# A change to a kernel

A Trainium2 kernel in raw Bass. Each change is traced through the code before it is run; then its result is given, and at the end why.

## The inputs

From the reference program:

~~~python
kernel_name = 'mk_conv_preact_d4_conv_nchw192_6d5073'
~~~

The reference program's inputs, by name, type and shape:

~~~text
x: float32 [2, 192, 96, 96]
L0_conv_w_reduce: float32 [180, 192]
L0_conv_b_reduce: float32 [180]
L0_conv_w_offset: float32 [360, 180]
L0_conv_b_offset: float32 [360]
L0_conv_w_dcnw: float32 [180, 180, 3, 3]
L0_conv_b_dcnw: float32 [180]
L0_conv_w_dcnh: float32 [180, 180, 3, 3]
L0_conv_b_dcnh: float32 [180]
L0_conv_w_expand: float32 [192, 180]
L0_conv_b_expand: float32 [192]
L0_conv_w_attn: float32 [2, 180]
L0_conv_b_attn: float32 [2]
L1_conv_merge_w: float32 [192, 192, 1, 1]
L1_conv_merge_b: float32 [192]
L2_conv_Wk: float32 [192, 192]
L2_conv_Wv: float32 [192, 192]
L2_conv_Wr: float32 [192, 192]
L2_conv_Wo: float32 [192, 192]
L2_conv_ln_g: float32 [192]
L2_conv_ln_b: float32 [192]
L2_conv_w_decay: float32 [192]
L2_conv_u: float32 [192]
L3_conv_W_in: float32 [768, 192]
L3_conv_conv_w: float32 [384, 1, 4]
L3_conv_conv_b: float32 [384]
L3_conv_W_x: float32 [44, 384]
L3_conv_W_dt: float32 [384, 12]
L3_conv_b_dt: float32 [384]
L3_conv_A_log: float32 [384, 16]
L3_conv_D: float32 [384]
L3_conv_W_out: float32 [192, 384]
~~~

## The kernel

This version passes the check below. Parts that the changes do not touch are left out, as marked.

~~~python
import numpy as np
import concourse.bass as bass
from concourse import mybir
from concourse.alu_op_type import AluOpType as ALU
from contextlib import ExitStack
F32 = mybir.dt.float32
I32 = mybir.dt.int32
ACT = mybir.ActivationFunctionType
AX = mybir.AxisListType
DS = bass.DynSlice
B, C, CM, H, W = 2, 192, 180, 96, 96
HW = H * W
NG, TAPS, CG = 10, 9, 18
NT = HW // 128
WIN = 8
# ... lines 16 to 23 left out
HM = CM // 2
class Phase:
# ... lines 26 to 36 left out
    def sb(self, shape, dt=F32):
        return self.ctx.enter_context(self.nc.sbuf_tensor(self._name("t"), shape, dt))
    def ps(self, shape):
        return self.ctx.enter_context(self.nc.psum_tensor(self._name("p"), shape, F32))
    def sem(self):
        return self.ctx.enter_context(self.nc.semaphore(self._name("s")))
    def sems(self, n):
        return [self.sem() for _ in range(n)]
    def tick(self, eng, sem):
        if self.cell is None:
            self.cell = self.sb([1, 16])
        self.turn = (self.turn + 1) % 16
        eng.memset(self.cell[:, self.turn:self.turn + 1], 0.0).then_inc(sem, 1)
# ... lines 50 to 57 left out
def group_norm_terms(nc, k, ST, nseg, GN):
    with Phase(nc, k.fresh("gn")) as p:
# ... lines 60 to 63 left out
        V = p.sb([HC, 4])
# ... lines 65 to 67 left out
        with p.block() as blk:
            @blk.vector
            def _(e):
# ... lines 71 to 80 left out
                e.tensor_tensor(Q[:, :], D[:, :], MV[:, :, 1], ALU.add).then_inc(s_q, 1)
                e.wait_ge(s_var, 1).then_inc(s_var, -1)
                e.tensor_scalar(V[:, :], PV[:, 0:4], EPS, None, ALU.add).then_inc(s_e, 1)
                e.wait_ge(s_sd, 1).then_inc(s_sd, -1)
                e.reciprocal(GN[:, :, 0], V[:, :]).then_inc(s_v, 1)
# ... lines 86 to 95 left out
            def _(e):
                e.wait_ge(s_e, 1).then_inc(s_e, -1)
                e.activation(V[:, :], V[:, :], ACT.Sqrt).then_inc(s_sd, 1)
def load_constants(nc, k):
    with Phase(nc, "cst") as p:
        s = p.sem()
        with p.block() as blk:
            @blk.sync
            def _(e):
                n = 0
                for dst, src in k.const_loads:
                    e.dma_start(dst, src).then_inc(s, 16)
                    n += 16
                e.wait_ge(s, n).then_inc(s, -n)
def first_norm_and_projections(nc, k):
# ... lines 111 to 113 left out
    with Phase(nc, "in") as p:
        X = p.sb([HC, 4, HW])
        ST = p.sb([HC, 4, 18, 6])
        GN = p.sb([HC, 4, 2])
# ... lines 118 to 135 left out
        BR = p.sb([HM, 2])
        BO = p.sb([HM, 4])
# ... lines 138 to 161 left out
        with p.block() as blk:
            @blk.sync
            def _(e):
                for dst, src in ((WR[:, :, :], k.d["w_reduceT"].rearrange("(k p) o -> p k o", p=HC)),
# ... lines 166 to 168 left out
                    e.dma_start(dst, src).then_inc(s_w, 16)
                e.wait_ge(s_w, 96).then_inc(s_w, -96)
                for s in s_wr:
                    e.sem_inc(s, 1)
                e.wait_ge(s_z, 1).then_inc(s_z, -1)
                for b in range(B):
                    for r0 in (0, PADT + H, PADT + H + 4):
                        e.dma_start(k.d["xrT"][b, r0:r0 + 4].rearrange("r p c -> p r c"), Z[:, :, :]).then_inc(s_zs, 16)
                for c, (b, r) in enumerate(chunks):
# ... lines 178 to 182 left out
                    for conv in range(2):
                        e.dma_start(k.d["sxd"][b, 3 * r:3 * r + 3, conv].rearrange("i k x -> k i x"),
                                    SX[:, q, conv, :].rearrange("k (i x) -> k i x", i=3)).then_inc(s_sx[q], 16)
# ... lines 186 to 190 left out
            def _(e):
                def norm(c):
                    b, r = chunks[c]
                    for ch in range(2):
                        e.activation(XN[:, c % 2, ch, :], X[:, 2 * b + ch, r * NP:(r + 1) * NP], ACT.Identity,
                                     bias=GN[:, 2 * b + ch, 1:2], scale=GN[:, 2 * b + ch, 0:1]).then_inc(s_xn, 1)
                e.wait_ge(s_wr[0], 1).then_inc(s_wr[0], -1)
                norm(0)
                for c in range(N):
# ... lines 200 to 202 left out
                    for h in range(2):
                        e.activation(XR[:, c % 2, h, :], PB[:, h, 0:NP], ACT.Identity,
                                     bias=BR[:, h:h + 1]).then_inc(s_xr, 1)
                    e.wait_ge(s_cy, 1).then_inc(s_cy, -1)
                    for h in range(2):
                        e.activation(SY[:, c % 2, h, :], PC[:, 2 + h, 0:NP], ACT.Identity,
                                     bias=BO[:, 2 + h:3 + h]).then_inc(s_sy, 1)
            @blk.tensor
            def _(e):
# ... lines 212 to 218 left out
                def offsets(c, tiles, sem):
# ... lines 220 to 223 left out
                    ins.then_inc(sem, 1)
                def turn(src, sem):
                    e.wait_ge(s_pt, 1).then_inc(s_pt, -1)
                    for r in range(RC):
                        for h in range(2):
                            o = (r % 2) * CM + h * HM
                            ins = e.transpose(PT[:, r // 2, o:o + HM], src[:, h, r * W:(r + 1) * W],
                                              k.ident[0:HM, 0:HM])
                    ins.then_inc(sem, 1)
# ... lines 233 to 244 left out
                for i in range(2):
                    ins = e.transpose(PT[0:1, i, 0:W], MX[:, i:i + 1], k.ident[0:W, 0:W])
                ins.then_inc(s_mt, 1)
            @blk.vector
            def _(e):
                e.memset(Z[:, :, :], 0.0).then_inc(s_z, 1)
                for q in range(2):
                    e.sem_inc(s_st1[q], 16)
                    e.sem_inc(s_sx[q], 32)
                    e.sem_inc(s_st2[q], 16)
                e.sem_inc(s_pt, 1)
                e.wait_ge(s_wr[2], 1).then_inc(s_wr[2], -1)
                for i in range(2):
                    e.tensor_tensor(BO[:, i:i + 1], BO[:, i:i + 1], KX[:, :], ALU.add).then_inc(s_v, 1)
                e.wait_ge(s_v, 2).then_inc(s_v, -2)
                for c in range(N):
# ... lines 261 to 263 left out
                    e.tensor_copy(XT[:, q, :].rearrange("p (u v) -> p u v", u=2), PTv).then_inc(s_pt, 1)
                    e.wait_ge(s_sx[q], 32).then_inc(s_sx[q], -32)
                    e.wait_ge(s_cx, 1).then_inc(s_cx, -1)
                    for h in range(2):
                        ins = e.scalar_tensor_tensor(out=SX[:, q, h, :], in0=PC[:, h, 0:NP], scalar=BO[:, h:h + 1],
                                                     in1=PXR[:, :], op0=ALU.add, op1=ALU.add)
# ... lines 270 to 272 left out
                    e.tensor_reduce(MM[:, 0, c:c + 1], PTv, AX.XY, ALU.max)
                    e.tensor_reduce(MM[:, 1, c:c + 1], PTv, AX.XY, ALU.min)
                    e.tensor_copy(OY[:, q, :].rearrange("p (u v) -> p u v", u=2), PTv).then_inc(s_o2, 1)
                    p.tick(e, s_pt)
                e.wait_ge(s_pt, 1).then_inc(s_pt, -1)
                e.tensor_reduce(MX[:, 0:1], MM[:, 0, :], AX.X, ALU.max)
                e.tensor_reduce(MX[:, 1:2], MM[:, 1, :], AX.X, ALU.min).then_inc(s_m, 1)
                e.wait_ge(s_mt, 1).then_inc(s_mt, -1)
                e.tensor_reduce(FL[:, 0:1], PT[0:1, 0, 0:W], AX.X, ALU.max).then_inc(s_v, 1)
                e.tensor_reduce(FL[:, 1:2], PT[0:1, 1, 0:W], AX.X, ALU.min).then_inc(s_v, 1)
                e.wait_ge(s_v, 2).then_inc(s_v, -2)
                e.tensor_scalar(FL[:, 2:3], FL[:, 0:1], FAR, None, ALU.is_gt).then_inc(s_v, 1)
                e.tensor_scalar(FL[:, 3:4], FL[:, 1:2], -FAR, None, ALU.is_lt).then_inc(s_v, 1)
                e.wait_ge(s_v, 2).then_inc(s_v, -2)
                e.tensor_tensor(FL[:, 2:3], FL[:, 2:3], FL[:, 3:4], ALU.max).then_inc(s_v, 1)
                e.wait_ge(s_v, 1).then_inc(s_v, -1)
                for i, (m, a) in enumerate(((NWIN - 1.0, 1.0), (-1.0, 1.0), (2.0, 0.0), (float(NT * NWIN), 0.0))):
                    e.tensor_scalar(FL[:, 4 + i:5 + i], FL[:, 2:3], m, a, ALU.mult, ALU.add).then_inc(s_v, 1)
                e.wait_ge(s_v, 4).then_inc(s_v, -4)
                e.tensor_copy(k.FLAG[:, :], FL[:, 4:8]).then_inc(s_v, 1)
                e.wait_ge(s_v, 1).then_inc(s_v, -1)
                for q in range(2):
                    e.wait_ge(s_st1[q], 16).then_inc(s_st1[q], -16)
                    e.wait_ge(s_sx[q], 32).then_inc(s_sx[q], -32)
                    e.wait_ge(s_st2[q], 16).then_inc(s_st2[q], -16)
def sample_and_convolve(nc, k):
    NB = 2 * NG
# ... lines 300 to 306 stand in the diff
    pieces.append(range(LEN * (NG - 1) // 128, NCK))
    with Phase(nc, "dc") as p:
# ... lines 309 to 320 stand in the diff
        FT = p.sb([HM, 2, 4, 128])
        QX = p.sb([W, 1])
# ... lines 323 to 332 stand in the diff
            nw = e.value_load(k.FLAG[0:1, 0:1], min_val=1, max_val=NWIN)
            for b in range(B):
                for y2 in range(NT // NRB):
                    with e.Fori(0, nw) as w:
                        body(b, y2, w)
        with p.block() as blk:
            @blk.sync
            def _(e):
                e.dma_start(WD[:, :, :, :], k.d["w_dcn"]).then_inc(s_w, 16)
                e.dma_start(QX[:, :], k.d["c_qx"]).then_inc(s_w, 16)
# ... lines 343 to 349 stand in the diff
                def tile_load(i, b, first):
                    e.dma_start(XW[:, i % 2, :, :], k.d["xrT"][b, DS(first, WIN + 2)].rearrange("r p c -> p r c"))\
# ... lines 352 to 368 stand in the diff
                        first = e.snap(near * (y + ((y * 43) >> 7)) + w * WIN + s0)
# ... lines 370 to 442 stand in the diff
            def _(e):
                e.wait_ge(s_wr[1], 1).then_inc(s_wr[1], -1)
                def sample(m):
                    i, j, g = m // NB % 2, m % NB, m % NG
                    if j == 0:
                        e.wait_ge(s_xw[i], 16).then_inc(s_xw[i], -16)
                    e.wait_ge(s_hx, 1).then_inc(s_hx, -1)
# ... lines 450 to 456 stand in the diff
                def turn_sum(i, conv):
                    for h in range(2):
# ... lines 459 to 485 stand in the diff
                                           WD[0:o, c, conv, :], start=(c == 0), stop=(c == NCK - 1),
                                           skip_group_check=True)
# ... lines 488 to 515 stand in the diff
                e.sem_inc(s_hyf, 2)
                e.sem_inc(s_ff, 1)
# ... lines 518 to 537 stand in the diff
                        e.wait_ge(s_hy, 1).then_inc(s_hy, -1)
                    e.wait_ge(s_t, 1).then_inc(s_t, -1)
                    hy = HY[:, i, :, :].rearrange("p c r -> p (c r)")[:, j * 72:(j + 1) * 72]
                    e.tensor_tensor(
                        Zt[:, n % 4, :].rearrange("p (b m i) -> p b m i", b=3, i=CG),
                        PT[n % 2][:, :, 0:432].rearrange("p b (m i) -> p b m i", i=CG),
                        hy.rearrange("p (b m) -> p b m", b=3).unsqueeze(3).to_broadcast([128, 3, 24, CG]),
# ... lines 545 to 585 stand in the diff
                e.wait_ge(s_hy, 1).then_inc(s_hy, -1)
def mix_and_expand(nc, k):
    RC = 4
    NP = RC * W
    NCH = H // RC
    N = B * NCH
    RF, RG, RO = 6, 3, 4
    with Phase(nc, "mx") as p:
        FB = p.sb([HM, RF, 3, 4, 128])
        XI = p.sb([HC, RF, 2, NP])
        XO = p.sb([HC, RO, 2, NP])
        G0 = p.sb([HM, RG, 2, NP])
        G1 = p.sb([HM, RG, 2, NP])
        WE = p.sb([HM, 2, C])
        BE = p.sb([HC, 2])
        BD = p.sb([HM, 4])
        WA = p.sb([HM, 2, 2])
        BA = p.sb([1, 2])
        ON = p.sb([1, HM])
        O1 = p.sb([128, 1])
        MN = p.sb([HM, B, 4])
        FA = p.sb([HM, B, 2])
        L = p.sb([1, B, 2])
        LM = p.sb([1, B])
        AT = p.sb([HM, B, 2])
        BB = p.sb([HM, B, 2])
        PL = p.ps([HM, 512])
        PE = [p.ps([HC, 2, 512]) for _ in range(3)]
        (s_w, s_o1, s_mean, s_v, s_fa, s_l, s_lx, s_ex, s_at, s_ab, s_bb, s_g0, s_g1, s_pe, s_xo, s_bn) = p.sems(16)
        s_fb = p.sems(RF)
        s_xi = p.sems(RF)
        s_st = p.sems(RO)
        with p.block() as blk:
            @blk.sync
            def _(e):
                for dst, src in ((WE[:, :, :], k.d["w_expT"].rearrange("(h p) o -> p h o", p=HM)), (BE[:, :], k.d["b_expT"]),
                                 (BD[:, :], k.d["b_dcnT"]), (WA[:, :, :], k.d["w_attnT"].rearrange("(h p) o -> p h o", p=HM)),
                                 (BA[:, :], k.d["b_attn"]), (ON[:, :], k.d["c_ones"][0:1, 0:HM])):
                    e.dma_start(dst, src).then_inc(s_w, 16)
                def load(c):
                    b, r, q = c // NCH, c % NCH, c % RF
                    r0 = 1 + b * NT + 3 * r
# ... lines 628 to 630 left out
                    e.dma_start(FB[:, q, :, :, :], k.d["fd"][r0:r0 + 3].rearrange("y c (h p) x -> p y (c h) x", p=HM))\
# ... lines 632 to 637 left out
            def _(e):
# ... lines 639 to 641 left out
                def store(c):
                    b, r, q = c // NCH, c % NCH, c % RO
                    e.wait_ge(s_bn, c + 1)
                    e.dma_start(k.d["x1"][b, :, :, r * NP:(r + 1) * NP].rearrange("h p n -> p h n"), XO[:, q, :, :])\
                        .then_inc(s_st[q], 16)
                for c in range(N):
# ... lines 648 to 651 left out
                    for h in range(2):
                        ins = e.activation(G0[:, q, h, :].rearrange("p (y x) -> p y x", x=128), FB[:, c % RF, :, h, :],
                                           ACT.Identity, bias=BB[:, b, h:h + 1], scale=AT[:, b, 1:2])
# ... lines 655 to 659 left out
                for q in range(RO):
                    e.wait_ge(s_st[q], 16 * (N // RO))
            @blk.tensor
            def _(e):
                e.wait_ge(s_o1, 1)
                for b in range(B):
# ... lines 666 to 669 left out
                e.wait_ge(s_w, 96)
                e.wait_ge(s_fa, 1)
                for b in range(B):
# ... lines 673 to 677 left out
                e.matmul(PL[:, 16:20], ON[:, :], L[:, :, :], start=True, stop=True).then_inc(s_ab, 1)
# ... lines 679 to 689 left out
            def _(e):
# ... lines 691 to 696 left out
                e.wait_ge(s_w, 96)
                e.wait_ge(s_mean, 1)
                chained(e.scalar_tensor_tensor(out=MN[:, :, :], in0=PL[:, 0:8].rearrange("p (b i) -> p b i", b=B),
                                               scalar=1.0 / HW, in1=BD[:, :].unsqueeze(1).to_broadcast([HM, B, 4]),
                                               op0=ALU.mult, op1=ALU.add))
                e.tensor_tensor(FA[:, :, :], MN[:, :, 0:2], MN[:, :, 2:4], ALU.add).then_inc(s_fa, 1)
                e.wait_ge(s_l, 1)
                chained(e.tensor_tensor(L[:, :, :], PL[0:1, 8:12].rearrange("p (b i) -> p b i", b=B),
                                        BA[:, :].unsqueeze(1).to_broadcast([1, B, 2]), ALU.add))
                chained(e.tensor_reduce(LM[:, :], L[:, :, :], AX.X, ALU.max))
                e.tensor_tensor(L[:, :, :], L[:, :, :], LM[:, :].unsqueeze(2).to_broadcast([1, B, 2]), ALU.subtract)\
                    .then_inc(s_lx, 1)
                e.wait_ge(s_ex, 1)
                chained(e.tensor_reduce(LM[:, :], L[:, :, :], AX.X, ALU.add))
                chained(e.reciprocal(LM[:, :], LM[:, :]))
                e.tensor_tensor(L[:, :, :], L[:, :, :], LM[:, :].unsqueeze(2).to_broadcast([1, B, 2]), ALU.mult)\
                    .then_inc(s_at, 1)
                e.wait_ge(s_ab, 1)
                chained(e.tensor_copy(AT[:, :, :], PL[:, 16:20].rearrange("p (b i) -> p b i", b=B)))
# ... lines 716 to 731 left out
                def expand(c):
# ... lines 733 to 735 left out
                    if c >= RO:
                        e.wait_ge(s_st[q], 16 * (c // RO))
                    for m in range(2):
                        e.scalar_tensor_tensor(out=XO[:, q, m, :], in0=PE[c % 3][:, m, 0:NP], scalar=BE[:, m:m + 1],
                                               in1=XI[:, c % RF, m, :], op0=ALU.add, op1=ALU.add).then_inc(s_xo, 1)
# ... lines 741 to 754 left out
        with p.block() as blk:
            @blk.sync
            def _(e):
# ... lines 758 to 763 left out
                for q in range(RO):
                    e.wait_ge(s_st[q], 16 * (N // RO)).then_inc(s_st[q], -16 * (N // RO))
def edges_and_merge(nc, k):
# ... lines 767 to 770 left out
    with Phase(nc, "ed") as p:
        GN = p.sb([HC, 4, 2])
# ... lines 773 to 781 left out
        PE = [p.ps([HC, 2, 512]) for _ in range(2)]
        s_w, s_v, s_z, s_xn, s_t, s_e, s_pe, s_xo, s_bf, s_tf, s_x1f = p.sems(11)
        s_wr = p.sems(2)
        s_x1 = p.sems(4)
        s_st = p.sems(2)
# ... lines 787 to 789 left out
        def at(r, dy, dx, h):
# ... lines 791 to 793 left out
        with p.block() as blk:
            @blk.sync
            def _(e):
                e.dma_start(WM[:, :, :], k.d["w_mergeT"].rearrange("(h p) o -> p h o", p=HC)).then_inc(s_w, 16)
                e.dma_start(BM[:, :], k.d["b_mergeT"]).then_inc(s_w, 16)
                e.wait_ge(s_w, 32).then_inc(s_w, -32)
                for s in s_wr:
                    e.sem_inc(s, 1)
                for b in range(B):
# ... lines 803 to 808 left out
                    for r in range(NCH):
# ... lines 810 to 812 left out
                        e.dma_start(k.d["x2"][b, :, :, r * NP:(r + 1) * NP].rearrange("h p n -> p h n"), XO[:, q, :, :])\
                            .then_inc(s_st[q], 16)
                for q in range(2):
                    e.wait_ge(s_st[q], 16).then_inc(s_st[q], -16)
            @blk.scalar
            def _(e):
                e.wait_ge(s_z, 1).then_inc(s_z, -1)
                for b in range(B):
                    if b:
                        e.wait_ge(s_bf, 1).then_inc(s_bf, -1)
                    for i in range(4):
                        e.wait_ge(s_x1[i], 16).then_inc(s_x1[i], -16)
                        for h in range(2):
                            e.activation(XPv[:, h, 1 + i * QR:1 + (i + 1) * QR, 1:1 + W],
                                         X1[:, h, i * QR * W:(i + 1) * QR * W].rearrange("p (y x) -> p y x", x=W),
                                         ACT.Identity, bias=GN[:, 2 * b + h, 1:2],
                                         scale=GN[:, 2 * b + h, 0:1]).then_inc(s_xn, 1)
            @blk.gpsimd
            def _(e):
                e.memset(XP[:, :, :], 0.0).then_inc(s_z, 1)
                for c, (b, r) in enumerate(chunks):
# ... lines 834 to 843 left out
                    ins.then_inc(s_t, 1)
# ... lines 845 to 856 left out
            def _(e):
                e.wait_ge(s_wr[1], 1).then_inc(s_wr[1], -1)
                def merge(c):
# ... lines 860 to 862 left out
                    if c >= 2:
                        e.wait_ge(s_st[q], 16).then_inc(s_st[q], -16)
                    for m in range(2):
                        e.scalar_tensor_tensor(out=XO[:, q, m, :], in0=PE[q][:, m, 0:NP], scalar=BM[:, m:m + 1],
                                               in1=X1[:, m, r * NP:(r + 1) * NP],
                                               op0=ALU.add, op1=ALU.add).then_inc(s_v, 1)
# ... lines 869 to 872 left out
                for c, (b, r) in enumerate(chunks):
                    q = c % 2
                    e.wait_ge(s_t, 1).then_inc(s_t, -1)
                    for h in range(2):
                        e.tensor_tensor(T1[:, q, h, :], T1[:, q, h, :], T2[:, q, h, :], ALU.add).then_inc(s_v, 1)
# ... lines 878 to 892 left out
def wkv(nc, k):
# ... lines 894 to 898 left out
    RKV, RX, RE, REV = 3, 2, 3, 4
    yf_v = k.d["yfd"].rearrange("b h p n -> b (h p) n")
    yb_v = k.d["ybd"].rearrange("b h p n -> b (h p) n")
    with Phase(nc, "wk") as p:
        GN = p.sb([HC, 4, 2])
# ... lines 904 to 907 left out
        S = p.sb([128, B, 3, 3, T + 1])
# ... lines 909 to 919 left out
        PP = [p.ps([128, 2, T]) for _ in range(2)]
# ... lines 921 to 928 left out
        s_st = p.sems(REV)
        def mirror(n):
            return 2 * (NCH - 1 - n // 2) + n % 2
        with p.block() as blk:
            @blk.sync
            def _(e):
                e.wait_ge(s_z, 1)
                for h in range(2):
                    for i, src in ((0, k.d["w_kT"]), (1, k.d["w_vT"])):
                        rows = src[h * HC:(h + 1) * HC, :]
                        e.dma_start(W1[:, i, h, :], rows[:, 0:128]).then_inc(s_w, 16)
                        e.dma_start(W2[:, i, 0, h, 0:64], rows[:, 128:C]).then_inc(s_w, 16)
                        e.dma_start(W2[:, i, 1, h, 64:128], rows[:, 128:C]).then_inc(s_w, 16)
                e.dma_start(EW[:, :], k.d["w_decayT"]).then_inc(s_w, 16)
                e.dma_start(U[:, :], k.d["uT"]).then_inc(s_w, 16)
# ... lines 944 to 953 left out
                def load_kv(n):
# ... lines 955 to 957 left out
                    src = k.d["kvd"][m]
                    if n - RKV < NF:
                        e.wait_ge(s_ks[q], 16 * ((n - RKV) // RKV + 1))
                    e.dma_start(KV[:, q, 0:4:3, :], src[:, 2:6:3, :]).then_inc(s_kl[q], 16)
                    e.dma_start(KV[:, q, 2:6:3, :], src[:, 0:4:3, :]).then_inc(s_kl[q], 16)
                    e.dma_start(KV[0:64, q, 1:5:3, :], src[64:128, 1:5:3, :]).then_inc(s_kl[q], 16)
                    e.dma_start(KV[64:128, q, 1:5:3, :], src[0:64, 1:5:3, :]).then_inc(s_kl[q], 16)
# ... lines 965 to 987 left out
            def _(e):
# ... lines 989 to 996 left out
                def norm(n):
# ... lines 998 to 1001 left out
                    for d in range(2):
                        for h in range(2):
                            x = XI[:, q, 2 * d + h, ::-1] if d else XI[:, q, 2 * d + h, :]
                            ins = e.activation(XN[:, q, 2 * d + h, :], x, ACT.Identity,
                                               bias=GN[:, 2 * b + h, 1:2], scale=GN[:, 2 * b + h, 0:1])
                    ins.then_inc(s_xn, 1)
                def unload(n, i):
                    q = n % RKV
                    if i == 0 and n >= RKV:
                        e.wait_ge(s_ev, n - RKV + 1)
                        e.wait_ge(s_ks[q], 16 * ((n - RKV) // RKV + 1))
                    e.wait_ge(s_mm, 3 * n + i + 1)
                    e.activation(KV[:, q, 2 * i:2 * i + 2, :], PP[(3 * n + i) % 2][:, :, :], ACT.Copy).then_inc(s_kv, 1)
# ... lines 1015 to 1062 left out
            def _(e):
                e.wait_ge(s_w, 16 * 14)
                for n in range(NF):
                    q = n % RX
                    e.wait_ge(s_xn, n + 1)
                    for t in range(6):
# ... lines 1069 to 1072 left out
                        dst = PP[g % 2][:, t % 2, :]
# ... lines 1074 to 1175 left out
def gate_and_project(nc, k):
# ... lines 1177 to 1180 left out
    with Phase(nc, "gp") as p:
        GN = p.sb([HC, 4, 2])
# ... lines 1183 to 1195 left out
        GB = p.sb([HC, 2, 2])
        AV = p.sb([HC, HC])
        EP = p.sb([HC, 1])
        PR = p.ps([HC, 2, T])
# ... lines 1200 to 1202 left out
        (s_w, s_xn, s_r, s_sg, s_s, s_h, s_m, s_d, s_sq, s_var, s_ln, s_rs, s_hn, s_af, s_po, s_xo, s_bn, s_ep) = p.sems(18)
        s_xi = p.sems(RX)
        s_yy = p.sems(RY)
        s_st = p.sems(R2)
        with p.block() as blk:
# ... lines 1208 to 1236 left out
            def _(e):
                def norm(n):
# ... lines 1239 to 1242 left out
                    for h in range(2):
                        ins = e.activation(XN[:, n % R2, h, :], XI[:, n % RX, h, :], ACT.Identity,
                                           bias=GN[:, 2 * b + h, 1:2], scale=GN[:, 2 * b + h, 0:1])
# ... lines 1246 to 1263 left out
                def affine(n):
                    e.wait_ge(s_hn, n + 1)
                    for h in range(2):
                        ins = e.activation(HN[:, n % 3, h, :], HN[:, n % 3, h, :], ACT.Identity,
                                           bias=GB[:, h, 1:2], scale=GB[:, h, 0:1])
# ... lines 1269 to 1328 left out
            def _(e):
# ... lines 1330 to 1341 left out
                def scale(n):
# ... lines 1343 to 1380 left out
DI = 2 * C
ND = DI // 128
RK = 12
NS = 16
def mamba_inputs(nc, k):
    T = 512
    NCH = HW // T
    with Phase(nc, "mi") as p:
        GN = p.sb([HC, 4, 2])
# ... lines 1390 to 1401 left out
        PP = p.sb([128, 2, ND, T])
# ... lines 1403 to 1423 left out
        with p.block() as blk:
# ... lines 1425 to 1456 left out
            def _(e):
# ... lines 1458 to 1462 left out
                def norm(n):
                    b = n // NCH
                    e.wait_ge(s_xi[n % 3], 16).then_inc(s_xi[n % 3], -16)
                    for h in range(2):
                        ins = e.activation(XN[:, n % 3, h, :], XI[:, n % 3, h, :], ACT.Identity,
                                           bias=GN[:, 2 * b + h, 1:2], scale=GN[:, 2 * b + h, 0:1])
# ... lines 1469 to 1549 left out
            def _(e):
# ... lines 1551 to 1558 left out
                def conv(n):
# ... lines 1560 to 1617 left out
def mamba_scan(nc, k):
# ... lines 1619 to 1625 left out
    with Phase(nc, "ms") as p:
# ... lines 1627 to 1630 left out
        BR = p.sb([NS, 2, T])
        UT = p.sb([128, 2, TB, WT])
# ... lines 1633 to 1654 left out
        s_st = p.sems(2)
        with p.block() as blk:
            @blk.sync
            def _(e):
# ... lines 1659 to 1674 left out
                def spread(i):
# ... lines 1676 to 1679 left out
                    src = k.d["bcd"][b, NS + n, t0:t0 + T]
# ... lines 1681 to 1701 left out
            def _(e):
# ... lines 1703 to 1705 left out
                def unload(c, tb):
                    e.wait_ge(s_pt, TB * c + tb + 1)
                    e.activation(UT[:, c % 2, tb, :], PO[:, tb % 2, 0:WT], ACT.Copy).then_inc(s_ev, 1)
# ... lines 1709 to 1716 left out
                for i in range(N):
# ... lines 1718 to 1728 left out
                    for tb in range(TB):
                        ins = e.activation(BU[:, i % RT, tb, :], UT[:, c % 2, tb, 0:DI], ACT.Copy,
                                           scale=UT[:, c % 2, tb, DI + n:DI + n + 1])
# ... lines 1732 to 1873 left out
def program(nc, ins, out, phases=PHASES, kind="Internal"):
# ... lines 1875 to 1953 left out
    ins = {n: nc.dram_tensor(n, a.shape, mybir.dt.from_np(a.dtype), kind="ExternalInput").ap()
           for n, a in arrays.items()}
# ... lines 1956 to 1959 left out
~~~

## The check

Each version is built for the chip and then run in the instruction-level simulator with its race detector on. The run must end, and the outputs must be finite and agree with the reference within bounds. A version can fail by a data race, a semaphore race, a deadlock, NaN or inf, wrong values, a read of memory that it has not written, or a refusal by the build. The simulator fills memory that was never written with NaN and refuses most reads of bytes that still belong to an earlier tile. The race detector takes semaphore waits and drains, with what follows from them, as order. Queue order serves between TensorE's matmuls and transposes, except in the row-tile case below; on another engine it does not order a compute instruction's write after an earlier compute instruction's read, whatever the distance. It also counts as data races, when nothing orders them, two engines on one PSUM bank and 32-partition quadrant, reads included; two matmuls from different row tiles of one tiling mode into one bank and quadrant; and two Pool instructions in which different Q7 cores both read or both write the same 16 partitions, the cores being counted from each operand's start partition. A wait on an engine's compute instruction covers its earlier compute instructions. Most reads of SBUF or PSUM bytes last written under another tensor's name are refused, padding included.

## Change 1, to the kernel above

~~~diff
--- before.py
+++ after.py
@@ -300,7 +300,8 @@
     NRB = 4
     NBB = NB * NRB
     NPX = TAPS * 128
-    NHX, AHEAD = 8, 6
+    RP, AHEAD, LEAD = 8, 12, 6
+    EXTRA = AHEAD // 2
     HALF = WIN // 2 * CG
     LEN = TAPS * CG
     pieces = [range(LEN * g // 128, LEN * (g + 1) // 128) for g in range(NG - 1)]
@@ -309,12 +310,12 @@
         WD = p.sb([128, NCK, 2, CM])
         XW = p.sb([W, 2, WIN + 2, CM])
         OYT = p.sb([128, 2, CM])
-        TAB = p.sb([128, 2, WIN + 1])
-        BX = p.sb([W, 5, 2, NPX])
-        HX = p.sb([W, NHX, NPX])
+        TAB = p.sb([128, NRB, WIN + 1])
+        HX = p.sb([W, RP, 2, NPX])
         HY = p.sb([128, 2, CM, WIN])
-        V = p.sb([128, 2, CM, WIN])
+        V = p.sb([128, CM, WIN])
         Zt = p.sb([128, 4, WIN * LEN])
+        ZQ = p.sb([128, 2, 2 * TAPS, 2 * CG])
         VA = p.sb([128, 2, NG * LEN])
         VT = p.sb([128, 2, 2, 128])
         ACC = p.sb([128, NRB, 2, CM])
@@ -323,10 +324,11 @@
         PT = [p.ps([128, 3, 512]) for _ in range(2)]
         PR = p.ps([128, 512])
         PF = p.ps([128, 512])
-        s_w, s_hy, s_ab, s_hx, s_t, s_z, s_va, s_tr, s_vt, s_bxf, s_f, s_ff, s_out, s_fin, s_rw, s_hyf, s_pt, s_va2, s_half, s_qt, s_sum = p.sems(21)
+        (s_w, s_hy, s_ab, s_hx, s_t, s_z, s_va, s_tr, s_vt, s_free, s_f, s_ff, s_out, s_fin, s_rw, s_hyf, s_pt, s_va2,
+         s_half, s_qt, s_sum, s_turn) = p.sems(22)
         s_xw = p.sems(2)
         s_row = p.sems(2)
-        s_bx = p.sems(5)
+        s_bx = p.sems(RP)
         s_wr = p.sems(2)
         s_st = p.sems(2)
         def loops(e, body):
@@ -343,7 +345,7 @@
                 e.wait_ge(s_w, 32).then_inc(s_w, -32)
                 for s in s_wr:
                     e.sem_inc(s, 1)
-                e.sem_inc(s_bxf, 5)
+                e.sem_inc(s_free, RP)
                 near = e.value_load(k.FLAG[0:1, 1:2], min_val=0, max_val=1)
                 s0 = e.value_load(k.FLAG[0:1, 2:3], min_val=0, max_val=2)
                 t0 = e.value_load(k.FLAG[0:1, 3:4], min_val=0, max_val=NT * NWIN)
@@ -352,17 +354,13 @@
                         .then_inc(s_xw[i % 2], 16)
                 def row_loads(i, b, ti, y):
                     e.dma_start(OYT[:, i % 2, :], k.oyd_v[b, DS(y, 1)].rearrange("a p c -> (a p) c")).then_inc(s_row[i % 2], 16)
-                    e.dma_start(TAB[:, i % 2, :],
+                    e.dma_start(TAB[:, i, :],
                                 k.d["c_tab"][DS(ti, 1)].rearrange("a p c -> (a p) c")).then_inc(s_row[i % 2], 16)
-                def pair_load(j2, b, y, q):
+                def pair_load(slot, b, y, q):
+                    e.wait_ge(s_free, 1).then_inc(s_free, -1)
                     src = k.d["sxd"][b, DS(y, 1)].rearrange("a c (q k) x -> (a c q) (k x)", q=5)
                     src = src[q:q + 1, :].partition_broadcast(W)
-                    e.dma_start(BX[:, j2 % 5, :, :].rearrange("p u n -> p (u n)"), src)\
-                        .then_inc(s_bx[j2 % 5], 16)
-                def store_tile(i, at, sem):
-                    e.wait_ge(s_out, 2).then_inc(s_out, -2)
-                    dst = k.d["fd"][DS(at, 1)].rearrange("y c (h p) x -> p (c h) (y x)", p=HM)
-                    e.dma_start(dst, FT[:, i % 2, :, :]).then_inc(sem, 16)
+                    e.dma_start(HX[:, slot, :, :].rearrange("p u n -> p (u n)"), src).then_inc(s_bx[slot], 16)
                 def body(b, y2, w):
                     for i in range(NRB):
                         y = y2 * NRB + i
@@ -370,73 +368,67 @@
                         ti = e.snap(t0 + w + y * NWIN)
                         row_loads(i, b, ti, y)
                         for q in range(10):
-                            e.wait_ge(s_bxf, 1).then_inc(s_bxf, -1)
+                            pair_load((10 * i + q) % RP, b, y, q)
                             if q == 0:
                                 tile_load(i, b, first)
-                            pair_load(q, b, y, q)
-                            if q == 6:
-                                done = b * NT + y if i else e.snap(((w + 15) >> 4) * NRB + (b * NT + y))
-                                last = (i - 1) % NRB
-                                store_tile(last, done, s_st[last % 2])
                 loops(e, body)
                 row_loads(0, 0, 0, 0)
-                e.wait_ge(s_bxf, 1).then_inc(s_bxf, -1)
-                tile_load(0, 0, 0)
-                pair_load(0, 0, 0, 0)
-                e.wait_ge(s_bxf, 1).then_inc(s_bxf, -1)
-                pair_load(1, 0, 0, 1)
-                e.wait_ge(s_bxf, 1).then_inc(s_bxf, -1)
-                pair_load(2, 0, 0, 2)
-                store_tile(NRB - 1, B * NT, s_fin)
-                e.wait_ge(s_fin, 16).then_inc(s_fin, -16)
-                e.wait_ge(s_bxf, 2).then_inc(s_bxf, -2)
+                for q in range(EXTRA):
+                    pair_load(q, 0, 0, q)
+                    if q == 0:
+                        tile_load(0, 0, 0)
+                e.wait_ge(s_free, RP - 3).then_inc(s_free, 3 - RP)
             @blk.scalar
             def _(e):
                 e.wait_ge(s_wr[0], 1).then_inc(s_wr[0], -1)
-                def hats(j, slot):
-                    q, u = (j // 2) % 5, j % 2
+                def hats(m):
+                    q, u = m // 2 % RP, m % 2
                     if u == 0:
                         e.wait_ge(s_bx[q], 16).then_inc(s_bx[q], -16)
-                    e.activation(BX[:, q, u, :], BX[:, q, u, :], ACT.Abs, bias=QX[:, 0:1]).then_inc(s_ab, 1)
+                    e.activation(HX[:, q, u, :], HX[:, q, u, :], ACT.Abs, bias=QX[:, 0:1]).then_inc(s_ab, 1)
                     e.wait_ge(s_ab, 1).then_inc(s_ab, -1)
-                    e.activation(HX[:, slot, :], BX[:, q, u, :], ACT.Relu, bias=1.0, scale=-1.0)\
-                        .then_inc(s_hx, 1)
+                    e.activation(HX[:, q, u, :], HX[:, q, u, :], ACT.Relu, bias=1.0, scale=-1.0).then_inc(s_hx, 1)
                 def row_weights(i, step):
                     o = slice(step // 2 * HM, step // 2 * HM + HM)
                     if step % 2 == 0:
-                        e.wait_ge(s_rw, 1).then_inc(s_rw, -1)
+                        e.wait_ge(s_rw, 2).then_inc(s_rw, -2)
                     if step == 0:
                         e.wait_ge(s_hyf, 1).then_inc(s_hyf, -1)
                     if step % 2 == 0:
-                        e.activation(V[:, i, o, :], V[:, i, o, :], ACT.Abs).then_inc(s_va2, 1)
+                        e.activation(V[:, o, :], V[:, o, :], ACT.Abs).then_inc(s_va2, 1)
                     else:
                         e.wait_ge(s_va2, 1).then_inc(s_va2, -1)
-                        e.activation(HY[:, i, o, :], V[:, i, o, :], ACT.Relu, bias=1.0, scale=-1.0).then_inc(s_hy, 1)
+                        e.activation(HY[:, i, o, :], V[:, o, :], ACT.Relu, bias=1.0, scale=-1.0).then_inc(s_hy, 1)
                 for step in range(4):
                     row_weights(0, step)
-                for j in range(AHEAD):
-                    hats(j, j)
+                for m in range(AHEAD):
+                    hats(m)
                 def keep_sum(i, conv):
+                    e.wait_ge(s_turn, 1).then_inc(s_turn, -1)
                     if conv == 0:
                         e.wait_ge(s_st[i], 16).then_inc(s_st[i], -16)
                     e.activation(FT[:, i, 2 * conv:2 * conv + 2, :].rearrange("p h x -> p (h x)"), PR[0:HM, 256:512],
                                  ACT.Copy).then_inc(s_out, 1)
+                def store_tile(i, at, sem):
+                    e.wait_ge(s_out, 2).then_inc(s_out, -2)
+                    dst = k.d["fd"][DS(at, 1)].rearrange("y c (h p) x -> p (c h) (y x)", p=HM)
+                    e.dma_start(dst, FT[:, i % 2, :, :]).then_inc(sem, 16)
                 def body(b, y2, w):
                     for n in range(NBB):
-                        e.wait_ge(s_tr, 1).then_inc(s_tr, -1)
-                        if n % NG == 1:
-                            keep_sum((n - 11) // NB % 2, n // NG % 2 ^ 1)
-                        for u, c in enumerate(pieces[n % NG]):
-                            o = min(128, NG * LEN - 128 * c)
-                            ins = e.activation(VT[0:o, n % 2, u, :], PR[0:o, u * 128:(u + 1) * 128], ACT.Copy)
-                        ins.then_inc(s_vt, 1)
-                        m = (n + AHEAD) % NBB
-                        hats(m % NB, m % NHX)
-                        if 14 <= n % NB < 18:
-                            row_weights((n // NB + 1) % 2, n % NB - 14)
+                        i, j = n // NB, n % NB
+                        if n % NG == 2:
+                            keep_sum((n - 12) // NB % 2, n // NG % 2 ^ 1)
+                        if j == 3:
+                            y = y2 * NRB + i
+                            done = b * NT + y if i else e.snap(((w + 15) >> 4) * NRB + (b * NT + y))
+                            store_tile((i - 1) % NRB, done, s_st[(i - 1) % 2])
+                        hats((n + AHEAD) % NBB)
+                        if j in (4, 5, 9, 10):
+                            row_weights((i + 1) % 2, (4, 5, 9, 10).index(j))
                 loops(e, body)
-                e.wait_ge(s_tr, 1).then_inc(s_tr, -1)
                 keep_sum(1, 1)
+                store_tile(NRB - 1, B * NT, s_fin)
+                e.wait_ge(s_fin, 16).then_inc(s_fin, -16)
                 e.wait_ge(s_hyf, 1).then_inc(s_hyf, -1)
                 e.wait_ge(s_st[0], 16).then_inc(s_st[0], -16)
             @blk.tensor
@@ -450,7 +442,7 @@
                     for t in range(TAPS):
                         ky = t // 3
                         ins = e.matmul(PT[j % 2][:, t // 3, (t % 3) * 144:(t % 3 + 1) * 144],
-                                       HX[:, m % NHX, t * 128:(t + 1) * 128],
+                                       HX[:, m // 2 % RP, m % 2, t * 128:(t + 1) * 128],
                                        XW[:, i, ky:ky + WIN, g * CG:(g + 1) * CG],
                                        start=True, stop=True)
                     ins.then_inc(s_t, 1)
@@ -459,27 +451,29 @@
                         ins = e.transpose(PR[0:HM, (2 + h) * 128:(3 + h) * 128], ACC[:, i, conv, h * HM:(h + 1) * HM],
                                           k.ident[:, :])
                     return ins
-                sample(0)
-                sample(1)
-                for j in range(2, 4):
+                for m in range(2):
+                    sample(m)
+                for m in range(2, LEAD):
                     e.wait_ge(s_pt, 1).then_inc(s_pt, -1)
-                    sample(j)
+                    if m % 2:
+                        e.sem_inc(s_free, 1)
+                    sample(m)
+                e.wait_ge(s_pt, 1).then_inc(s_pt, -1)
                 def body(b, y2, w):
                     for n in range(NBB):
-                        j, m = n % NB, (n + 4) % NBB
+                        j = n % NB
                         conv, g = j // NG, j % NG
                         e.wait_ge(s_va, 1).then_inc(s_va, -1)
                         for u, c in enumerate(pieces[g]):
                             o = min(128, NG * LEN - 128 * c)
                             ins = e.transpose(PR[0:o, u * 128:(u + 1) * 128],
                                               VA[:, n // NG % 2, 128 * c:128 * c + o], k.ident[:, :])
-                        if g == 1:
-                            ins = turn_sum((n - 11) // NB % NRB, conv ^ 1)
                         ins.then_inc(s_tr, 1)
-                        sample(m)
+                        if g == 2:
+                            e.wait_ge(s_ff, 1).then_inc(s_ff, -1)
+                            turn_sum((n - 12) // NB % NRB, conv ^ 1).then_inc(s_turn, 1)
+                        sample((n + LEAD) % NBB)
                         e.wait_ge(s_vt, 1).then_inc(s_vt, -1)
-                        if g == 0:
-                            e.wait_ge(s_ff, 1).then_inc(s_ff, -1)
                         for u, c in enumerate(pieces[g]):
                             o = min(128, NG * LEN - 128 * c)
                             ins = e.matmul(PF[:, conv * CM:(conv + 1) * CM], VT[0:o, n % 2, u, :],
@@ -488,28 +482,32 @@
                         if g == NG - 1:
                             ins.then_inc(s_f, 1)
                         elif j % 2 == 0:
-                            ins.then_inc(s_bxf, 1)
+                            ins.then_inc(s_free, 1)
                 loops(e, body)
                 e.wait_ge(s_ff, 1).then_inc(s_ff, -1)
-                turn_sum(NRB - 1, 1).then_inc(s_tr, 1)
-                e.wait_ge(s_hx, 2).then_inc(s_hx, -2)
+                turn_sum(NRB - 1, 1).then_inc(s_turn, 1)
+                e.wait_ge(s_hx, AHEAD - LEAD).then_inc(s_hx, LEAD - AHEAD)
                 e.wait_ge(s_va, 2).then_inc(s_va, -2)
             @blk.gpsimd
             def _(e):
                 def halve(n):
                     z = Zt[:, n % 4, :].rearrange("p (t m) -> p t m", t=TAPS)
                     if n >= 2:
-                        e.wait_ge(s_sum, 1).then_inc(s_sum, -1)
-                        e.sem_inc(s_va, 1)
+                        if n % 2:
+                            e.wait_ge(s_sum, 1).then_inc(s_sum, -1)
+                            e.sem_inc(s_va, 2)
+                        else:
+                            e.wait_ge(s_qt, 1).then_inc(s_qt, -1)
                     e.wait_ge(s_z, 1).then_inc(s_z, -1)
                     e.tensor_tensor(z[:, :, 0:HALF], z[:, :, 0:HALF], z[:, :, HALF:2 * HALF], ALU.add)\
                         .then_inc(s_half, 1)
                 def body(b, y2, w):
                     for n in range(NBB):
-                        halve(n + 4)
-                for n in range(4):
+                        halve(n + 5)
+                for n in range(5):
                     halve(n)
                 loops(e, body)
+                e.wait_ge(s_z, 1).then_inc(s_z, -1)
             @blk.vector
             def _(e):
                 e.sem_inc(s_st[0], 16)
@@ -518,20 +516,26 @@
                 e.memset(ACC[:, :, :, :], 0.0)
                 e.memset(k.SUM[:, :, :, :], 0.0)
                 e.memset(FT[:, :, :, :], 0.0).then_inc(s_out, 1)
-                def rows(i, h):
-                    if h == 0:
-                        e.wait_ge(s_row[i], 32).then_inc(s_row[i], -32)
-                    o = slice(h * HM, h * HM + HM)
-                    e.tensor_tensor(V[:, i, o, :], OYT[:, i, o].unsqueeze(2).to_broadcast([128, HM, WIN]),
-                                    TAB[:, i, 0:WIN].unsqueeze(1).to_broadcast([128, HM, WIN]), ALU.add)\
+                def rows(i, s):
+                    if s == 0:
+                        e.wait_ge(s_row[i % 2], 32).then_inc(s_row[i % 2], -32)
+                    o = slice(s * (CM // 4), (s + 1) * (CM // 4))
+                    e.tensor_tensor(V[:, o, :], OYT[:, i % 2, o].unsqueeze(2).to_broadcast([128, CM // 4, WIN]),
+                                    TAB[:, i, 0:WIN].unsqueeze(1).to_broadcast([128, CM // 4, WIN]), ALU.add)\
                         .then_inc(s_rw, 1)
                 def add_up(b, i, conv):
                     e.wait_ge(s_f, 1).then_inc(s_f, -1)
                     total = k.SUM[:, b, conv, :]
                     e.tensor_tensor(total, total, PF[:, conv * CM:(conv + 1) * CM], ALU.add)
                     a = ACC[:, i, conv, :]
-                    e.scalar_tensor_tensor(out=a, in0=a, scalar=TAB[:, i % 2, WIN:WIN + 1],
+                    e.scalar_tensor_tensor(out=a, in0=a, scalar=TAB[:, i, WIN:WIN + 1],
                                            in1=PF[:, conv * CM:(conv + 1) * CM], op0=ALU.mult, op1=ALU.add).then_inc(s_ff, 1)
+                def unload(n):
+                    e.wait_ge(s_tr, 1).then_inc(s_tr, -1)
+                    for u, c in enumerate(pieces[n % NG]):
+                        o = min(128, NG * LEN - 128 * c)
+                        ins = e.tensor_copy(VT[0:o, n % 2, u, :], PR[0:o, u * 128:(u + 1) * 128])
+                    ins.then_inc(s_vt, 1)
                 def weigh(n):
                     i, j = n // NB % 2, n % NB
                     if j % NG == 0:
@@ -545,41 +549,46 @@
                         ALU.mult).then_inc(s_z, 1)
                     if j == NB - 1:
                         p.tick(e, s_hyf)
-                def rows_of(n):
-                    return Zt[:, n % 4, :].rearrange("p (t r i) -> p t r i", t=TAPS, r=WIN)
                 def quarter(n):
-                    e.wait_ge(s_half, 1).then_inc(s_half, -1)
-                    z = Zt[:, n % 4, :].rearrange("p (t m) -> p t m", t=TAPS)
-                    e.tensor_tensor(z[:, :, 0:2 * CG], z[:, :, 0:2 * CG], z[:, :, 2 * CG:4 * CG], ALU.add)\
-                        .then_inc(s_qt, 1)
+                    e.wait_ge(s_half, 2).then_inc(s_half, -2)
+                    z = Zt[:, n % 4:n % 4 + 2, :].rearrange("p s (t m) -> p (s t) m", t=TAPS)
+                    e.tensor_tensor(ZQ[:, n // 2 % 2, :, :], z[:, :, 0:2 * CG], z[:, :, 2 * CG:4 * CG], ALU.add)\
+                        .then_inc(s_qt, 2)
                 def sum_rows(n):
                     g = n % NG
                     e.wait_ge(s_qt, 1).then_inc(s_qt, -1)
-                    z = rows_of(n)
-                    e.tensor_tensor(VA[:, n // NG % 2, g * LEN:(g + 1) * LEN].rearrange("p (t i) -> p t i", t=TAPS),
-                                    z[:, :, 0, :], z[:, :, 1, :], ALU.add).then_inc(s_sum, 1)
+                    z = ZQ[:, n // 2 % 2, :, :]
+                    e.tensor_tensor(VA[:, n // NG % 2, g * LEN:(g + 2) * LEN].rearrange("p (t i) -> p t i", i=CG),
+                                    z[:, :, 0:CG], z[:, :, CG:2 * CG], ALU.add).then_inc(s_sum, 1)
                 def body(b, y2, w):
-                    for n in range(4, NBB + 4):
-                        weigh(n)
-                        quarter(n - 1)
-                        if n % NG == 3:
-                            add_up(b, (n - 13) // NB, (n - 13) // NG % 2)
-                        sum_rows(n - 2)
-                        if n % NB in (15, 16):
-                            rows((n // NB + 1) % 2, n % NB - 15)
-                for h in range(2):
-                    rows(0, h)
+                    for n in range(NBB):
+                        m = n + 5
+                        unload(n)
+                        if m % NB in (7, 9, 11, 13):
+                            rows((m // NB + 1) % NRB, (m % NB - 7) // 2)
+                        if m % 2 == 0:
+                            quarter(m - 2)
+                        else:
+                            sum_rows(m - 3)
+                        weigh(m + 1)
+                        if n % NG == NG - 1:
+                            add_up(b, n // NB, n // NG % 2)
+                for s in range(4):
+                    rows(0, s)
                 weigh(0)
                 p.tick(e, s_pt)
                 weigh(1)
                 p.tick(e, s_pt)
+                weigh(2)
+                p.tick(e, s_pt)
                 quarter(0)
-                weigh(2)
-                quarter(1)
+                weigh(3)
+                p.tick(e, s_pt)
                 sum_rows(0)
-                weigh(3)
+                weigh(4)
+                p.tick(e, s_pt)
                 quarter(2)
-                sum_rows(1)
+                weigh(5)
                 loops(e, body)
                 e.wait_ge(s_half, 1).then_inc(s_half, -1)
                 e.wait_ge(s_qt, 1).then_inc(s_qt, -1)
~~~

### Trace

1. The hunks in order.
 - Constants: `NHX` and the old `AHEAD` go; `RP, AHEAD, LEAD = 8, 12, 6`, `EXTRA = 6`.
 - Buffers: `BX` goes; `HX` becomes `[W, 8, 2, 1152]`; `TAB` gets `NRB` rows; `V` loses its double; `ZQ` is new.
 - Semaphores: `s_free` replaces `s_bxf`, `s_turn` is new, `s_bx` has 8.
 - SP: `pair_load` waits for `s_free`; `store_tile` moves to ScalarE.
 - ScalarE: `hats` in place, `row_weights` at j 4, 5, 9, 10; the copies into `VT` leave.
 - TensorE: lead 6; `turn_sum` at g == 2 signals `s_turn`.
 - Pool: `halve` leads by 5, waits alternate.
 - VectorE: `unload`, quarter rows, paired `quarter` and `sum_rows`.

2. Space per partition. `BX` was 5·2·1152·4 = 46080 bytes, old `HX` 8·1152·4 = 36864, new `HX` 73728. `V` drops from 11520 to 5760. `ZQ` adds 2·18·36·4 = 5184; `TAB` adds 72. Net: −46080 + 36864 − 5760 + 5184 + 72 = −9720, so space shrinks. Semaphores: 22 + 2 + 2 + 8 + 2 + 2 = 38 against 21 + 13 = 34, below the 256 on the core, of which some are reserved.

3. SP ring. `s_free` starts at 8. Per body 40 pairs, with 40 mod 8 = 0, so `(10 * i + q) % RP` agrees with `m // 2 % RP` in `hats` and `sample`, m taken mod 80. The tail loads slots 0 to 5. TensorE frees: the prologue gives 1 at m = 3 and m = 5. In body, `elif j % 2 == 0` gives j = 0, 2, ..., 18, ten per tile. g == NG − 1 occurs at odd j only, so none is lost. At n = 0, after `sample(6)`, the third free covers pair 2 (m = 4, 5), which `sample(5)` has read. In general the free at even n follows `sample(n+6)`, whose predecessor n+5 ends pair (n+4)/2. The prologue's frees at m = 3 and 5 sit before `sample(m)`, as sequencer increments.

4. Which pair do those prologue frees claim? The one at m = 3 comes after `wait_ge(s_pt, 1)` and before `sample(3)`. Samples issued by then: 0, 1, 2, so only pair 0 is complete. The one at m = 5 frees pair 1 after samples 0 to 4. Is sample 1 finished at m = 3? The `s_pt` ticks come from VectorE after `weigh(0)` and `weigh(1)`; `weigh(m)` waits `s_t` from sample m. The wait at m = 3 takes the second tick, after `weigh(1)`, so sample 1 is complete. At m = 5 the fourth tick follows `weigh(3)`, so pair 1 is complete. These close on VectorE's completions. The body's increment rides on a matmul, and TensorE matmuls complete in order by the Trainium skill's TensorE page, so that closes too.

5. `s_pt` counts: prologue waits at m = 2, 3, 4, 5 and one after make five; VectorE's ticks follow `weigh(0)` to `weigh(4)`, five. `PT[j % 2]` is overwritten by `sample(5)` after tick 4 (`weigh(3)`), right. In body, `sample(n+6)` writes the bank of `weigh(n+4)`. At n = 0 the fifth tick covers it. At n = 1 `sample(7)` needs `weigh(5)`: TensorE waits `s_va` and, at the end of n = 0, `s_vt` from `unload(0)`. `unload(0)` comes after prologue `weigh(5)` on VectorE, and a wait on an engine's compute instruction covers its earlier compute instructions. In body VectorE's order is `unload(n)`, ..., `weigh(n+6)`; `sample(n+6)` precedes the matmuls' `s_vt` wait of n, but follows that of n−1, given by `unload(n−1)`, which follows `weigh(n+4)`. Closed.

6. Does `weigh(n+6)` deadlock with `s_t`? It needs `sample(n+6)`, issued after the transposes of n and before the `s_vt` wait. `unload(n)` needs only `s_tr`. No cycle.

7. `s_va`: Pool gives 2 per odd `halve`, n ≥ 3. Prologue `halve(0..4)`: halve(3) waits `s_sum` from `sum_rows(0)`, giving 2. TensorE n = 0, 1 take them. Body `halve(5)` takes `sum_rows(2)`, giving n = 2, 3. `sum_rows(m-3)` with m = 5 runs at n = 0: sum_rows(2). It waits `s_qt` 1. `quarter` gives 2: one for Pool's even `halve`, one for `sum_rows`. Two waiters share `s_qt`: Pool waits ≥ 1 and subtracts, VectorE waits ≥ 1 and subtracts. Could one take both? `quarter(0)` gives 2; `sum_rows(0)` takes 1, `halve(2)` takes 1. `halve(4)` is the next Pool taker and needs `halve(3)`, which needs `s_sum` of `sum_rows(0)`. So VectorE has taken its unit first. For the next quarter: `quarter(2)` precedes `sum_rows(2)`; if `halve(2)` had not yet taken its unit, 3 could be present, but `quarter(2)` waits `s_half` for halve(2) and halve(3), both later. The takes balance and are ordered.

8. Pool's `s_half`: `quarter(n)` waits for 2, halve(n) and halve(n+1). Prologue `quarter(0)` needs halve(0), halve(1): no `s_qt` wait there. `quarter(2)` needs halve(2), halve(3); `halve(3)` needs `sum_rows(0)` earlier and `s_z` of `weigh(3)`. In body n = 1, m = 6: `quarter(4)` needs `halve(4)` and `halve(5)`; `halve(5)` needs `s_sum` of `sum_rows(2)` at n = 0 and `weigh(5)`. Fine. At n = 3, `quarter(6)` needs `halve(7)`, needing `sum_rows(4)` at n = 2 and `weigh(7)` at n = 1. Fine. `Zt` reuse: `weigh(n+4)` overwrites the slot after `quarter` on VectorE itself: weigh(4) writes slot 0 read by `quarter(0)`, and the detector does not take queue order for a write after a read on VectorE. Between them `sum_rows(0)` waits `s_qt` raised by `quarter(0)`. `weigh(6)` (slot 2) at n = 0 follows `sum_rows(2)`, which waits `s_qt` from `quarter(2)`. `weigh(5)` (slot 1) runs after `sum_rows(0)`. Weigh(7) at n = 1 follows too. Closed. But if `sum_rows(2)` meets a unit from elsewhere, order is lost; step 7 leaves two units, both of that quarter.

9. `ZQ` slot n//2 % 2: `quarter(4)` overwrites slot 0 read by `sum_rows(0)`; `halve(5)` waits `s_sum` of `sum_rows(2)` and feeds `s_half`, so reads are ordered. `VA` halves: `sum_rows` for the next half writes a half whose transposes ended ten or more blocks ago, covered by `s_tr` in `unload`.

10. PR and `VT`. Transposes of n+1 write PR[0:256] after the `s_vt` wait of n. `turn_sum` writes PR columns 256 to 511, the same bank, while VectorE's `unload(n)` reads columns 0 to 255. At g == 2 `s_tr` is raised by the transposes before `turn_sum`, so `unload(n)` may read the bank while TensorE's `turn_sum` writes it. Does `s_ff` order them? `add_up` at n = 9 raises `s_ff` long before n = 12's `unload`; it holds `turn_sum` behind `add_up`, not behind `unload(12)`. Is there any other wait between? Lines from `ins.then_inc(s_tr, 1)` to `turn_sum` hold only `s_ff`. The old code put the increment after `turn_sum`, so the reader waited for both; now it does not.

11. Second pair on that bank: `keep_sum` on ScalarE reads PR[0:90, 256:512] after `s_turn`, while VectorE's `unload(12)` reads and TensorE's transposes of n = 13 write the same bank. TensorE at n = 13 waits `s_va` and earlier `s_vt`, none from ScalarE's `s_out` by that point. `PR = p.ps([128, 512])` is exactly one 2 KiB bank, and partitions 0 to 89 cover quadrants 0 to 2, shared by transposes with o up to 128. The Trainium skill's PSUM page says two engines on one bank and quadrant collide even at disjoint columns, reads against reads included.

12. Remaining places. `store_tile` on ScalarE waits `s_out` 2: the two `keep_sum`s, at n%20 == 2 and 12, or the initial memset's; its `FT` read completes by `s_st`. `V` single: `rows` at m%20 = 7 to 13 and `row_weights` at 4, 5, 9, 10 with `s_rw` 2; quarter 0 of the next tile rewrites `V` after the old `HY` is long consumed. No earlier failure shows there.

13. Weighing: the counts balance and no cycle appears, so the run proceeds to n = 2 of the first body. There `unload(2)` and `turn_sum` both follow the same `s_tr` transposes and nothing orders them, with `keep_sum` a third party on the bank. The detector looks at order, so this should be met on any schedule. The forecast is a PSUM bank race on `PR`.

Verdict before the run: it fails with a data race (chance of passing: 4 in 100).

### Result

The version failed with a data race.

~~~text
PsumBankConflict: PSUM bank conflict (core 0): DVE READ(dc_p17) and the earlier PE WRITE(dc_p17) both use PSUM bank 6, partitions 0-31, and nothing orders them: the earlier instruction is PE instruction #1427 and engine DVE is only synchronized with PE instructions through #1425.
Prior Instruction I-22636 :  PE Matmult out=[dt.float32@dc_p17_set+384:[[512, 90], [1, 128]]] in=[dt.float32@top_t1_set:[[128, 128], [1, 128]], dt.float32@dc_t12_set+1350:[[1440, 128], [1, 90]]] start_tensor_calc=True stop_tensor_calc=True is_transpose=True tile_size=(128, 128) tile_position=(0, 0)  update:S[dc_s40]++1
Current Instruction I-76334 : DVE TensorCopy out=[dt.float32@dc_t11_set:[[512, 128], [1, 128]]] in=[dt.float32@dc_p17_set:[[512, 128], [1, 128]]]  update:S[dc_s27]++1
~~~

## Trying a fix

Steps 10 and 11 found this: PE #1427 is `turn_sum`'s second transpose (PR+384, ACC+1350), beyond `s_tr` at #1425; DVE's copy is `unload(2)`. VectorE should make both copies behind `s_tr`. Separately, SP's final `s_free` balance is 8 + 2 − 6 = 4, not `RP - 3`.

~~~diff
--- before.py
+++ after.py
@@ -326,5 +326,5 @@
         PF = p.ps([128, 512])
         (s_w, s_hy, s_ab, s_hx, s_t, s_z, s_va, s_tr, s_vt, s_free, s_f, s_ff, s_out, s_fin, s_rw, s_hyf, s_pt, s_va2,
-         s_half, s_qt, s_sum, s_turn) = p.sems(22)
+         s_half, s_qt, s_sum) = p.sems(21)
         s_xw = p.sems(2)
         s_row = p.sems(2)
@@ -378,5 +378,5 @@
                     if q == 0:
                         tile_load(0, 0, 0)
-                e.wait_ge(s_free, RP - 3).then_inc(s_free, 3 - RP)
+                e.wait_ge(s_free, RP - 4).then_inc(s_free, 4 - RP)
             @blk.scalar
             def _(e):
@@ -404,10 +404,4 @@
                 for m in range(AHEAD):
                     hats(m)
-                def keep_sum(i, conv):
-                    e.wait_ge(s_turn, 1).then_inc(s_turn, -1)
-                    if conv == 0:
-                        e.wait_ge(s_st[i], 16).then_inc(s_st[i], -16)
-                    e.activation(FT[:, i, 2 * conv:2 * conv + 2, :].rearrange("p h x -> p (h x)"), PR[0:HM, 256:512],
-                                 ACT.Copy).then_inc(s_out, 1)
                 def store_tile(i, at, sem):
                     e.wait_ge(s_out, 2).then_inc(s_out, -2)
@@ -417,6 +411,4 @@
                     for n in range(NBB):
                         i, j = n // NB, n % NB
-                        if n % NG == 2:
-                            keep_sum((n - 12) // NB % 2, n // NG % 2 ^ 1)
                         if j == 3:
                             y = y2 * NRB + i
@@ -427,5 +419,4 @@
                             row_weights((i + 1) % 2, (4, 5, 9, 10).index(j))
                 loops(e, body)
-                keep_sum(1, 1)
                 store_tile(NRB - 1, B * NT, s_fin)
                 e.wait_ge(s_fin, 16).then_inc(s_fin, -16)
@@ -469,8 +460,8 @@
                             ins = e.transpose(PR[0:o, u * 128:(u + 1) * 128],
                                               VA[:, n // NG % 2, 128 * c:128 * c + o], k.ident[:, :])
-                        ins.then_inc(s_tr, 1)
                         if g == 2:
                             e.wait_ge(s_ff, 1).then_inc(s_ff, -1)
-                            turn_sum((n - 12) // NB % NRB, conv ^ 1).then_inc(s_turn, 1)
+                            ins = turn_sum((n - 12) // NB % NRB, conv ^ 1)
+                        ins.then_inc(s_tr, 1)
                         sample((n + LEAD) % NBB)
                         e.wait_ge(s_vt, 1).then_inc(s_vt, -1)
@@ -486,5 +477,5 @@
                 loops(e, body)
                 e.wait_ge(s_ff, 1).then_inc(s_ff, -1)
-                turn_sum(NRB - 1, 1).then_inc(s_turn, 1)
+                turn_sum(NRB - 1, 1).then_inc(s_tr, 1)
                 e.wait_ge(s_hx, AHEAD - LEAD).then_inc(s_hx, LEAD - AHEAD)
                 e.wait_ge(s_va, 2).then_inc(s_va, -2)
@@ -531,6 +522,13 @@
                     e.scalar_tensor_tensor(out=a, in0=a, scalar=TAB[:, i, WIN:WIN + 1],
                                            in1=PF[:, conv * CM:(conv + 1) * CM], op0=ALU.mult, op1=ALU.add).then_inc(s_ff, 1)
+                def keep_sum(i, conv):
+                    if conv == 0:
+                        e.wait_ge(s_st[i], 16).then_inc(s_st[i], -16)
+                    e.tensor_copy(FT[:, i, 2 * conv:2 * conv + 2, :].rearrange("p h x -> p (h x)"), PR[0:HM, 256:512])\
+                        .then_inc(s_out, 1)
                 def unload(n):
                     e.wait_ge(s_tr, 1).then_inc(s_tr, -1)
+                    if n % NG == 2:
+                        keep_sum((n - 12) // NB % 2, n // NG % 2 ^ 1)
                     for u, c in enumerate(pieces[n % NG]):
                         o = min(128, NG * LEN - 128 * c)
@@ -591,4 +589,6 @@
                 weigh(5)
                 loops(e, body)
+                e.wait_ge(s_tr, 1).then_inc(s_tr, -1)
+                keep_sum(1, 1)
                 e.wait_ge(s_half, 1).then_inc(s_half, -1)
                 e.wait_ge(s_qt, 1).then_inc(s_qt, -1)
~~~

Only TensorE and VectorE now touch `PR`: `s_tr` follows every write, and `s_vt` follows both copies, so the next transposes wait for them. `s_out` still feeds the store, and `s_st` now holds VectorE back before it rewrites `FT`; stores come well before their slots return, so no cycle shows. The tail balances at four units of `s_free`. What remains is an unseen race among the many new pairings. Chance of passing: 85 in 100.

The patched version passed the check.

The pass shows that the patched version meets the check; it was not run on a chip. Both pairs on `PR` are ordered and the last wait can be met, so the patch cures the faults. It gives up the overlap of `turn_sum` with `unload`, and ScalarE's share of that copy. The new tail count of 4 was not tested alone, and the tail wait of 5 was never reached, as the run of change 1 stopped earlier.

## Why change 1 failed

The deciding rule, from the Trainium skill's PSUM page, is that accesses of two engines to one bank and quadrant need an order, disjoint columns or not. Before the change `s_tr` stood after `turn_sum`, and ScalarE did both reads of `PR`. Where the accesses overlap, a chip raises `PSUM_COLLISION`, the run ends with status 1004, and the reader mostly gets wrong data.

For the second fault: a closing wait may ask for no more units than the initial ones plus the frees minus the loads.

The trace in hindsight. Step 10 decided it, and its order of events holds. Step 11's second pair, `keep_sum` on ScalarE, does not appear in the message; the patched version removes it by copying on VectorE.

Step 13, "the counts balance and no cycle appears", is false: by the count in the try four units of `s_free` remain, but SP waits for `RP - 3` = 5, so by that arithmetic the block could not end. Step 3 left that tail wait unchecked. The patched version waits for 4.

Step 9, "ten or more blocks ago", is false: the half's last transposes are at n = −1 and `sum_rows(10)` runs at n = 8, nine blocks later. The order through `s_tr` holds all the same.

Step 12, "the old `HY` is long consumed", is false: at n = 2 of a tile `weigh` still reads that `HY`. What protects `V` is the `s_hy` wait in `weigh`.

To carry over. When a copy out of a PSUM bank moves to another engine, check that every access of another engine to that bank and quadrant, reads and disjoint columns included, is ordered before the copy or after it. When a ring's size or prologue changes, recount its closing wait as initial units plus frees minus loads.
